# A change to a kernel

A Trainium2 kernel in raw Bass. Each change is traced through the code before it is run; then its result is given, and at the end why.

## The inputs

The reference program's inputs, by name, type and shape:

~~~text
r_dense_features: float32 [512, 128]
ids: int32 [512, 26]
tbl_0: float32 [12500, 128]
tbl_1: float32 [1250, 128]
tbl_2: float32 [125000, 128]
tbl_3: float32 [1250, 128]
tbl_4: float32 [12500, 128]
tbl_5: float32 [12500, 128]
tbl_6: float32 [1000, 128]
tbl_7: float32 [1250, 128]
tbl_8: float32 [1250, 128]
tbl_9: float32 [1250, 128]
tbl_10: float32 [12500, 128]
tbl_11: float32 [1250, 128]
tbl_12: float32 [1000, 128]
tbl_13: float32 [1000, 128]
tbl_14: float32 [1250, 128]
tbl_15: float32 [12500, 128]
tbl_16: float32 [1250, 128]
tbl_17: float32 [1000, 128]
tbl_18: float32 [12500, 128]
tbl_19: float32 [1250, 128]
tbl_20: float32 [1000, 128]
tbl_21: float32 [1250, 128]
tbl_22: float32 [1000, 128]
tbl_23: float32 [1250, 128]
tbl_24: float32 [1000, 128]
tbl_25: float32 [12500, 128]
W_top1: float32 [607, 512]
b_top1: float32 [512]
W_top2: float32 [512, 256]
b_top2: float32 [256]
W_top3: float32 [256, 1]
~~~

## The kernel

This version passes the check below.

~~~python
from contextlib import ExitStack
import concourse.bass as bass
from concourse import mybir
P = 128
ALU = mybir.AluOpType
ACT = mybir.ActivationFunctionType
F32 = mybir.dt.float32
F32R = mybir.dt.float32r
I32 = mybir.dt.int32
Q = 4
QP = P // Q
LINE = 4
SAMPLES = 4
PARTS = 2
ROWS_A_CHUNK = 125
MOST_CHUNKS = 10
DVE_CHUNKS = {8: (3, 6), 10: (4, 7)}
PICKED = 9
RAW = 3
def dlrm_tower(nc, dense, ids, ids_by_table, tables, W1, b1, W2, b2, W3, out):
    B, D = dense.shape
    F = len(tables)
    N = F + 1
    H1 = W1.shape[1]
    H2 = W2.shape[1]
    TILES = B // P
    M1, M2 = H1 // P, H2 // P
    GROUPS = P // SAMPLES // PARTS
    K = ROWS_A_CHUNK
    chunks_of = [tables[f].shape[0] // K if tables[f].shape[0] % K == 0 else 0 for f in range(F)]
    picked = [f for c in DVE_CHUNKS for f in range(F) if chunks_of[f] == c][:PICKED]
    gathered_tables = [f for f in range(F) if f not in picked]
    A = len(picked)
    assert A == PICKED and max(DVE_CHUNKS) == MOST_CHUNKS and B * 4 <= 2048
    lines = []
    for t in range(TILES):
        features = [1 + f for f in gathered_tables]
        first = LINE - 1 if t == 0 else LINE
        alone = len(features) - (t == TILES - 1)
        lines += [(t, features[:first])]
        lines += [(t, features[i:min(i + LINE, alone)]) for i in range(first, alone, LINE)]
        lines += [(t, features[alone:])] * (t == TILES - 1)
    assert TILES == LINE
    def line_of(t, f):
        return next(k for k, (tile, features) in enumerate(lines) if tile == t and f in features)
    def lines_of(tiles):
        return sum(t < tiles for t, _ in lines)
    HALF_TURN = N // 2
    FOLD_K = 3
    FOLD_I = N // FOLD_K
    FOLD = FOLD_I * HALF_TURN
    WIDE = 2 * QP
    assert D == P and N + Q <= QP and N % 2 == 1 and FOLD_I * FOLD_K == N and FOLD <= P
    assert W1.shape[0] == 2 * D + N * (N - 1) // 2
    def first_pair_row(j):
        return D + j * N - j * (j + 1) // 2
    def runs(features):
        found, i = [], 0
        while i < len(features):
            step = features[i + 1] - features[i] if i + 1 < len(features) else 1
            n = 1
            while i + n < len(features) and features[i + n] == features[i] + n * step:
                n += 1
            if n == 2 and step > 1 and i + 2 < len(features):
                n, step = 1, 1
            found.append((i, features[i], step, n))
            i += n
        return found
    wrapped = [(j, max(j + HALF_TURN + 1, FOLD_I * k), min(N, FOLD_I * (k + 1)) - max(j + HALF_TURN + 1, FOLD_I * k))
               for j in range(HALF_TURN) for k in range(FOLD_K) if FOLD_I * (k + 1) > j + HALF_TURN + 1]
    W_PAIR_LOADS = N - 1 + len(wrapped) + 1
    def first_phase():
        line = 0
        yield "ids", 0
        yield "ids", 1
        for i in range(A):
            yield "pick", i
            if i + 2 < A:
                yield "ids", i + 2
            if i == 0:
                yield "turn_dense", 0
            if line < lines_of(2):
                yield "turn", line
                line += 1
    LINES_AMID = (1, 1, 2)
    LINES_BEHIND = (1, 2, 1)
    def later_phases():
        line = min(A, lines_of(2))
        for t in range(TILES):
            while line < lines_of(t + 1):
                yield "turn", line
                line += 1
            amid = LINES_AMID[t] if t < TILES - 1 else 0
            behind = LINES_BEHIND[t] if t < TILES - 1 else 0
            yield "interact", PARTS * t
            if t > 0:
                yield "layer2", t - 1
            yield "interact", PARTS * t + 1
            yield "dense", t
            if t > 0:
                yield "layer3", t - 1
            for _ in range(amid):
                yield "turn", line
                line += 1
            yield "fold", FOLD_K * t
            yield "fold", FOLD_K * t + 1
            yield "layer1", FOLD_K * t
            yield "fold", FOLD_K * t + 2
            yield "layer1", FOLD_K * t + 1
            yield "layer1", FOLD_K * t + 2
            for _ in range(behind):
                yield "turn", line
                line += 1
        yield "layer2", TILES - 1
        yield "layer3", TILES - 1
    order = [*first_phase(), *later_phases()]
    def before(what, work):
        return sum(w == what for w, _ in order[:order.index(work)])
    pick_copied_by = ["act" if i % 2 else "dve" for i in range(A)]
    with ExitStack() as ctx:
        def sb(name, shape, dt=F32):
            return ctx.enter_context(nc.sbuf_tensor(name, shape, dt))
        def psum(name, shape):
            return ctx.enter_context(nc.psum_tensor(name, shape, F32))
        def sem(name):
            return ctx.enter_context(nc.semaphore(name))
        ids_sb = sb("ids_sb", [P, TILES, F], I32)
        ids_by_row = sb("ids_by_row", [F, B], I32)
        ids_round = sb("ids_round", [P, B], F32R)
        ident_round = sb("ident_round", [P, P], F32R)
        dense_sb = sb("dense_sb", [P, TILES, D])
        dense_turned = sb("dense_turned", [P, TILES, P])
        rows = sb("rows", [P, 2, F - A, D])
        raw = sb("raw", [K, RAW, MOST_CHUNKS, D])
        high = sb("high", [K, RAW, MOST_CHUNKS, D], F32R)
        low = sb("low", [K, RAW, MOST_CHUNKS, D], F32R)
        onehot = sb("onehot", [K, 2, MOST_CHUNKS, B], F32R)
        row_of = {c: sb(f"row_of_{c}", [K, c]) for c in DVE_CHUNKS}
        minus_row_of = {c: sb(f"minus_row_of_{c}", [K, c]) for c in DVE_CHUNKS}
        turned = sb("turned", [P, TILES, P, N])
        z = sb("z", [P, N, WIDE])
        folded = sb("folded", [P, N, HALF_TURN])
        pairs = sb("pairs", [P, FOLD_K, P])
        ident = sb("ident", [P, P])
        w_pairs = sb("w_pairs", [FOLD + 1, FOLD_K, H1])
        w_dense = sb("w_dense", [P, 2, H1])
        w2 = sb("w2", [P, M1, H2])
        w3 = sb("w3", [P, M2])
        bias2 = sb("bias2", [P, M2])
        h1 = sb("h1", [P, M1, P])
        h2 = sb("h2", [P, M2, P])
        y = sb("y", [1, B])
        ps_turn = [psum(f"ps_turn{i}", [P, LINE, P]) for i in range(2)]
        ps_pairs = psum("ps_pairs", [P, QP, QP])
        ps_mlp = [psum(f"ps_mlp{i}", [P, LINE, P]) for i in range(2)]
        ps_out = psum("ps_out", [P, LINE, P])
        ps_fold_bank = psum("ps_fold", [P, LINE, P])
        ps_fold = ps_fold_bank[0:FOLD, 0:FOLD_K, :]
        ps_h1 = [ps_mlp[m // 2][:, m % 2, :] for m in range(M1)]
        ps_h2 = [ps_out[:, 0, :], ps_fold_bank[:, FOLD_K, :]]
        ps_y = ps_out[0:1, 1, :]
        ps_picked = ps_mlp
        ps_ids_dve = [ps_pairs[:, i * QP // 2:(i + 1) * QP // 2, :].rearrange("p g j -> p (g j)") for i in range(2)]
        ps_ids_act = [ps[:, :, :].rearrange("p t b -> p (t b)") for ps in (ps_out, ps_fold_bank)]
        ids0_loaded = sem("ids0_loaded")
        ids_loaded = sem("ids_loaded")
        dense_loaded = sem("dense_loaded")
        ident_zeroed = sem("ident_zeroed")
        constants_ready = sem("constants_ready")
        gathered = [sem(f"gathered_{k}") for k in range(len(lines))]
        raw_loaded = [sem(f"raw_loaded_{i}") for i in range(RAW)]
        w_pairs_loaded = sem("w_pairs_loaded")
        w_dense_loaded = sem("w_dense_loaded")
        w_dense_summed = sem("w_dense_summed")
        w2_loaded = sem("w2_loaded")
        small_loaded = sem("small_loaded")
        ids_by_row_loaded = sem("ids_by_row_loaded")
        ids_cleared = sem("ids_cleared")
        ids_rounded = sem("ids_rounded")
        ident_rounded = sem("ident_rounded")
        ids_ps = sem("ids_ps")
        high_ready = sem("high_ready")
        low_ready = sem("low_ready")
        onehot_dve = sem("onehot_dve")
        distance_act = sem("distance_act")
        onehot_act = sem("onehot_act")
        picked_ps = sem("picked_ps")
        picked_act = sem("picked_act")
        picked_dve = sem("picked_dve")
        turned_ps = sem("turned_ps")
        turned_act = sem("turned_act")
        pairs_ps = sem("pairs_ps")
        squares_ready = sem("squares_ready")
        z_ready = sem("z_ready")
        folded_act = sem("folded_act")
        fold_ps = sem("fold_ps")
        pairs_act = sem("pairs_act")
        ones_ready = sem("ones_ready")
        h1_ps = sem("h1_ps")
        h1_act = sem("h1_act")
        h1_dve = sem("h1_dve")
        h2_ps = sem("h2_ps")
        h2_act = sem("h2_act")
        h2_dve = sem("h2_dve")
        y_ps = sem("y_ps")
        y_ready = sem("y_ready")
        y_stored = sem("y_stored")
        def wait_picks(eng, n):
            for who, copied in (("act", picked_act), ("dve", picked_dve)):
                if who in pick_copied_by[:n]:
                    eng.wait_ge(copied, pick_copied_by[:n].count(who))
        def wait_lines(eng, n):
            eng.wait_ge(turned_act, 1 + n)
        def line_bank(k):
            return ps_turn[(k + 1) % 2]
        def copy_turned(copy, k):
            t, features = lines[k]
            for i, f, step, n in runs(features):
                last = copy(turned[:, t, :, f:f + step * (n - 1) + 1:step],
                            line_bank(k)[:, i:i + n, :].rearrange("d n b -> d b n"))
            return last
        def copy_picked(copy, i):
            return copy(turned[:, :, :, 1 + picked[i]], ps_picked[i % 2][:, :, :])
        def diagonals(k):
            return bass.AP(z, k * FOLD_I * (WIDE + 1) + 1, [[N * WIDE, P], [WIDE + 1, FOLD_I], [1, HALF_TURN]])
        block = ctx.enter_context(nc.Block())
        @block.sync
        def _(sp):
            def load_raw(i):
                if i >= RAW:
                    sp.wait_ge(low_ready, i - RAW + 1)
                whole = K // 16 * 16
                c = chunks_of[picked[i]]
                table = tables[picked[i]].rearrange("(p c) d -> p c d", c=c)
                for p0, p1 in ((0, whole), (whole, K)):
                    sp.dma_start(raw[p0:p1, i % RAW, 0:c, :], table[p0:p1]).then_inc(raw_loaded[i % RAW], 16)
            def load_w_pairs(i):
                k, r = divmod(i, FOLD_I)
                n = min(HALF_TURN, N - 1 - i)
                sp.dma_start(w_pairs[r * HALF_TURN:r * HALF_TURN + n, k, :],
                             W1[first_pair_row(i):first_pair_row(i) + n, :]).then_inc(w_pairs_loaded, 16)
            def load_w_wrapped(j, i, n):
                k, r = divmod(i, FOLD_I)
                p0 = r * HALF_TURN + N - 1 - (i - j)
                p1 = p0 + (HALF_TURN - 1) * (n - 1) + 1
                r0 = first_pair_row(j) + i - j - 1
                sp.dma_start(w_pairs[p0:p1:HALF_TURN - 1, k, :], W1[r0:r0 + n, :]).then_inc(w_pairs_loaded, 16)
            sp.dma_start(ids_sb[:, 0, :], ids[0:P, :]).then_inc(ids0_loaded, 16)
            sp.dma_start(ids_by_row[:, :], ids_by_table[:, :]).then_inc(ids_by_row_loaded, 16)
            load_raw(0)
            sp.dma_start(ids_sb[:, 1:TILES, :],
                         ids[P:B, :].rearrange("(t p) f -> p t f", p=P)).then_inc(ids_loaded, 16)
            load_raw(1)
            sp.dma_start(dense_sb[:, :, :], dense.rearrange("(t p) d -> p t d", p=P)).then_inc(dense_loaded, 16)
            load_raw(2)
            for i in range(RAW, A):
                load_raw(i)
                if i == RAW:
                    sp.dma_start(w_dense[:, 0, :], W1[0:D, :]).then_inc(w_dense_loaded, 16)
                    sp.dma_start(w_dense[:, 1, :], W1[W1.shape[0] - D:W1.shape[0], :]).then_inc(w_dense_loaded, 16)
                    sp.dma_start(w2[:, :, :], W2.rearrange("(k p) n -> p k n", p=P)).then_inc(w2_loaded, 16)
                if i == RAW + 1:
                    for j in range(FOLD_I):
                        load_w_pairs(j)
                if i == RAW + 2:
                    for j in range(FOLD_I, 2 * FOLD_I):
                        load_w_pairs(j)
                if i == RAW + 3:
                    for j in range(2 * FOLD_I, N - 1):
                        load_w_pairs(j)
            for j, i, n in wrapped:
                load_w_wrapped(j, i, n)
            sp.dma_start(w_pairs[FOLD:FOLD + 1, 0, :], b1.rearrange("(o n) -> o n", o=1)).then_inc(w_pairs_loaded, 16)
            with nc.allow_non_contiguous_dma(reason="biases and the last weights, one value per partition"):
                sp.dma_start(bias2[:, :], b2.rearrange("(m p) -> p m", p=P)).then_inc(small_loaded, 16)
                sp.dma_start(w3[:, :], W3.rearrange("(m p) o -> p (m o)", p=P)).then_inc(small_loaded, 16)
            sp.wait_ge(y_ready, TILES)
            sp.dma_start(out.rearrange("b o -> o b"), y[:, :]).then_inc(y_stored, 16)
            sp.wait_ge(y_stored, 16)
        @block.gpsimd
        def _(pool):
            nc.gpsimd.memset(ident[:, :], 0.0).then_inc(ident_zeroed, 1)
            pool.wait_ge(ident_zeroed, 1)
            nc.gpsimd.affine_select(out=ident[:, :], in_=ident[:, :], compare_op=ALU.not_equal, fill=1.0,
                                    base=0, pattern=[[-1, P]], channel_multiplier=1).then_inc(constants_ready, 1)
            for c in DVE_CHUNKS:
                nc.gpsimd.iota(row_of[c][:, :], [[1, c]], base=0, channel_multiplier=c,
                               allow_small_or_imprecise_dtypes=True).then_inc(constants_ready, 1)
                nc.gpsimd.iota(minus_row_of[c][:, :], [[-1, c]], base=0, channel_multiplier=-c,
                               allow_small_or_imprecise_dtypes=True).then_inc(constants_ready, 1)
            for t in range(TILES):
                if t == 0:
                    pool.wait_ge(ids0_loaded, 16)
                if t == 1:
                    pool.wait_ge(ids_loaded, 16)
                if t >= 2:
                    pool.wait_ge(turned_ps, 1 + lines_of(t - 1))
                for i, f in enumerate(gathered_tables):
                    pool.indirect_dma_start(
                        rows[:, t % 2, i, :], None, tables[f],
                        bass.IndirectOffsetOnAxis(ids_sb[:, t, f:f + 1], 0),
                    ).then_inc(gathered[line_of(t, 1 + f)], 16)
        @block.tensor
        def _(pe):
            def spread_ids(i):
                if i == 0:
                    pe.wait_ge(ident_rounded, 1)
                    pe.wait_ge(ids_rounded, 1)
                if i >= 2:
                    pe.wait_ge(onehot_dve, 2 * (i - 1))
                    pe.wait_ge(onehot_act, i - 1)
                one = ident_round[:, picked[i]:picked[i] + 1].to_broadcast([P, P])
                for ps_ids in (ps_ids_dve, ps_ids_act):
                    mm = pe.matmul(ps_ids[i % 2], one, ids_round[:, :], start=True, stop=True)
                mm.then_inc(ids_ps, 1)
            def pick(i):
                c_all = chunks_of[picked[i]]
                c_first, c_dve = DVE_CHUNKS[c_all]
                if i >= 2:
                    wait_picks(pe, i - 1)
                pe.wait_ge(high_ready, i + 1)
                for part in (high, low):
                    if part is low:
                        pe.wait_ge(low_ready, i + 1)
                    for c in range(c_all):
                        if c == 0:
                            pe.wait_ge(onehot_dve, 2 * i + 1)
                        elif c == c_first:
                            pe.wait_ge(onehot_dve, 2 * i + 2)
                        elif c == c_dve:
                            pe.wait_ge(onehot_act, i + 1)
                        mm = pe.matmul(ps_picked[i % 2][:, :, :].rearrange("d t b -> d (t b)"), part[:, i % RAW, c, :],
                                       onehot[:, i % 2, c, :],
                                       start=(c == 0 and part is high), stop=(c == c_all - 1 and part is low))
                mm.then_inc(picked_ps, 1)
            def turn_dense():
                pe.wait_ge(constants_ready, 1)
                pe.wait_ge(dense_loaded, 16)
                for t in range(TILES):
                    mm = pe.transpose(ps_turn[0][:, t, :], dense_sb[:, t, :], ident[:, :])
                mm.then_inc(turned_ps, 1)
            def turn(k):
                t, features = lines[k]
                pe.wait_ge(gathered[k], 16 * len(features))
                if k >= 1:
                    wait_lines(pe, k - 1)
                for i, f in enumerate(features):
                    mm = pe.transpose(line_bank(k)[:, i, :],
                                      rows[:, t % 2, gathered_tables.index(f - 1), :], ident[:, :])
                mm.then_inc(turned_ps, 1)
            def interact(u):
                t, part = divmod(u, PARTS)
                if part == 0:
                    if t == 0:
                        wait_picks(pe, A)
                        pe.wait_ge(ones_ready, 1)
                    wait_lines(pe, lines_of(t + 1))
                    if t >= 1:
                        pe.wait_ge(z_ready, FOLD_K * t)
                for g in range(part * GROUPS, (part + 1) * GROUPS):
                    for s in range(SAMPLES):
                        one = turned[:, t, QP * s + g, :]
                        mm = pe.matmul(ps_pairs[QP * s:QP * s + N, g, 0:N], one, one, start=True, stop=True)
                if part == PARTS - 1:
                    mm.then_inc(pairs_ps, 1)
            def layer1_dense(t):
                if t == 0:
                    pe.wait_ge(w_dense_summed, 1)
                else:
                    pe.wait_ge(h1_act, t)
                    pe.wait_ge(h1_dve, t)
                for m in range(M1):
                    pe.matmul(ps_h1[m], w_dense[:, 0, m * P:m * P + P], dense_turned[:, t, :],
                              start=(m % 2 == 0), stop=False, skip_group_check=True)
            def fold(f):
                if f % FOLD_K == 0 and f > 0:
                    pe.wait_ge(h2_dve, f // FOLD_K)
                pe.wait_ge(folded_act, f + 1)
                part = folded[:, f % FOLD_K * FOLD_I:(f % FOLD_K + 1) * FOLD_I, :]
                pe.transpose(ps_fold[:, f % FOLD_K, :], part.rearrange("b i d -> b (i d)"), ident[:, :]).then_inc(fold_ps, 1)
            def layer1(f):
                if f == 0:
                    pe.wait_ge(w_pairs_loaded, 16 * W_PAIR_LOADS)
                pe.wait_ge(pairs_act, f + 1)
                k = f % FOLD_K
                rows_in = FOLD + (k == 0)
                for m in range(M1):
                    mm = pe.matmul(ps_h1[m], w_pairs[0:rows_in, k, m * P:m * P + P], pairs[0:rows_in, k, :],
                                   start=False, stop=(k == FOLD_K - 1), skip_group_check=True)
                    if k == FOLD_K - 1 and m % 2 == 1:
                        mm.then_inc(h1_ps, 1)
            def layer2(t):
                if t == 0:
                    pe.wait_ge(w2_loaded, 16)
                else:
                    pe.wait_ge(y_ready, t)
                half = M1 // 2
                for k0 in (0, half):
                    if k0 == 0:
                        pe.wait_ge(h1_act, t + 1)
                    else:
                        pe.wait_ge(h1_dve, t + 1)
                    for m in range(M2):
                        for k in range(k0, k0 + half):
                            mm = pe.matmul(ps_h2[m], w2[:, k, m * P:m * P + P], h1[:, k, :],
                                           start=(k == 0), stop=(k == M1 - 1))
                        if k == M1 - 1:
                            mm.then_inc(h2_ps, 1)
            def layer3(t):
                if t == 0:
                    pe.wait_ge(small_loaded, 32)
                pe.wait_ge(h2_act, t + 1)
                for k in range(M2):
                    if k == 1:
                        pe.wait_ge(h2_dve, t + 1)
                    mm = pe.matmul(ps_y, w3[:, k:k + 1], h2[:, k, :],
                                   start=(k == 0), stop=(k == M2 - 1))
                mm.then_inc(y_ps, 1)
            for what, n in order:
                if what == "turn_dense":
                    turn_dense()
                elif what == "ids":
                    spread_ids(n)
                elif what == "pick":
                    pick(n)
                elif what == "turn":
                    turn(n)
                elif what == "interact":
                    interact(n)
                elif what == "dense":
                    layer1_dense(n)
                elif what == "fold":
                    fold(n)
                elif what == "layer1":
                    layer1(n)
                elif what == "layer2":
                    layer2(n)
                else:
                    layer3(n)
        @block.scalar
        def _(act):
            def copy(dst, src):
                return nc.scalar.activation(dst, src, ACT.Copy)
            def split_high(i):
                act.wait_ge(raw_loaded[i % RAW], 32 * (i // RAW + 1))
                if i >= RAW:
                    act.wait_ge(picked_ps, i - RAW + 1)
                c = chunks_of[picked[i]]
                copy(high[:, i % RAW, 0:c, :], raw[:, i % RAW, 0:c, :]).then_inc(high_ready, 1)
            def onehot_rest(i):
                act.wait_ge(ids_ps, i + 1)
                if i >= 2:
                    act.wait_ge(picked_ps, i - 1)
                c_all = chunks_of[picked[i]]
                c_dve = DVE_CHUNKS[c_all][-1]
                for c in range(c_dve, c_all):
                    last = nc.scalar.activation(onehot[:, i % 2, c, :], ps_ids_act[i % 2][0:K, :],
                                                ACT.Abs, bias=minus_row_of[c_all][:, c:c + 1])
                last.then_inc(distance_act, 1)
                act.wait_ge(distance_act, i + 1)
                part = onehot[:, i % 2, c_dve:c_all, :]
                nc.scalar.activation(part, part.bitcast(F32), ACT.Relu, bias=1.0, scale=-1.0).then_inc(onehot_act, 1)
            act.wait_ge(constants_ready, 1 + 2 * len(DVE_CHUNKS))
            copy(ident_round[:, :], ident[:, :]).then_inc(ident_rounded, 1)
            onehot_rest(0)
            split_high(0)
            split_high(1)
            for what, n in order:
                if what == "turn_dense":
                    act.wait_ge(turned_ps, 1)
                    copy(dense_turned[:, :, :], ps_turn[0][:, :, :])
                    copy(turned[:, :, :, 0], ps_turn[0][:, :, :]).then_inc(turned_act, 1)
                elif what == "pick":
                    if n + 1 < A:
                        onehot_rest(n + 1)
                    if n + 2 < A:
                        split_high(n + 2)
                    if pick_copied_by[n] == "act":
                        act.wait_ge(picked_ps, n + 1)
                        copy_picked(copy, n).then_inc(picked_act, 1)
                elif what == "turn":
                    act.wait_ge(turned_ps, n + 2)
                    copy_turned(copy, n).then_inc(turned_act, 1)
                elif what == "fold":
                    k = n % FOLD_K
                    act.wait_ge(z_ready, n + 1)
                    if n >= FOLD_K:
                        act.wait_ge(fold_ps, n - FOLD_K + 1)
                    copy(folded[:, k * FOLD_I:(k + 1) * FOLD_I, :], diagonals(k)).then_inc(folded_act, 1)
                    act.wait_ge(fold_ps, n + 1)
                    copy(pairs[0:FOLD, k, :], ps_fold[:, k, :]).then_inc(pairs_act, 1)
                elif what == "layer1" and n % FOLD_K == FOLD_K - 1:
                    t = n // FOLD_K
                    act.wait_ge(h1_ps, 2 * t + 1)
                    nc.scalar.activation(h1[:, 0:M1 // 2, :], ps_mlp[0][:, 0:M1 // 2, :], ACT.Relu).then_inc(h1_act, 1)
                elif what == "layer2":
                    if n == 0:
                        act.wait_ge(small_loaded, 32)
                    act.wait_ge(h2_ps, M2 * n + 1)
                    nc.scalar.activation(h2[:, 0, :], ps_h2[0], ACT.Relu, bias=bias2[:, 0:1]).then_inc(h2_act, 1)
        @block.vector
        def _(dve):
            def copy(dst, src):
                return nc.vector.tensor_copy(dst, src)
            def split_low(i):
                dve.wait_ge(high_ready, i + 1)
                if i >= RAW:
                    dve.wait_ge(picked_ps, i - RAW + 1)
                c = chunks_of[picked[i]]
                nc.vector.tensor_tensor(low[:, i % RAW, 0:c, :], raw[:, i % RAW, 0:c, :],
                                        high[:, i % RAW, 0:c, :].bitcast(F32), ALU.subtract).then_inc(low_ready, 1)
            def onehot_first(i):
                dve.wait_ge(ids_ps, i + 1)
                if i >= 2:
                    dve.wait_ge(picked_ps, i - 1)
                c_all = chunks_of[picked[i]]
                c0 = 0
                for c1 in DVE_CHUNKS[c_all]:
                    n = [K, c1 - c0, B]
                    nc.vector.tensor_tensor(onehot[:, i % 2, c0:c1, :],
                                            ps_ids_dve[i % 2][0:K, :].unsqueeze(1).to_broadcast(n),
                                            row_of[c_all][:, c0:c1].unsqueeze(2).to_broadcast(n),
                                            ALU.is_equal).then_inc(onehot_dve, 1)
                    c0 = c1
            nc.vector.memset(ids_round[:, :].bitcast(F32), 0.0).then_inc(ids_cleared, 1)
            nc.vector.memset(pairs[P - QP:P, 0, :], 1.0).then_inc(ones_ready, 1)
            dve.wait_ge(ids_cleared, 1)
            dve.wait_ge(ids_by_row_loaded, 16)
            copy(ids_round[0:F, :], ids_by_row[:, :]).then_inc(ids_rounded, 1)
            dve.wait_ge(constants_ready, 1 + 2 * len(DVE_CHUNKS))
            onehot_first(0)
            split_low(0)
            for what, n in order:
                if what == "pick":
                    if n + 1 < A:
                        onehot_first(n + 1)
                        split_low(n + 1)
                    if pick_copied_by[n] == "dve":
                        dve.wait_ge(picked_ps, n + 1)
                        copy_picked(copy, n).then_inc(picked_dve, 1)
                    if n == A - 1:
                        dve.wait_ge(w_dense_loaded, 32)
                        nc.vector.tensor_tensor(w_dense[:, 0, :], w_dense[:, 0, :], w_dense[:, 1, :],
                                                ALU.add).then_inc(w_dense_summed, 1)
                elif what == "interact" and n % PARTS == PARTS - 1:
                    t = n // PARTS
                    dve.wait_ge(pairs_ps, t + 1)
                    if t:
                        dve.wait_ge(folded_act, FOLD_K * t)
                    for k in range(FOLD_K):
                        i0, i1 = k * FOLD_I, (k + 1) * FOLD_I
                        again = max(i0, N - HALF_TURN)
                        squares = nc.vector.transpose(z[:, i0:i1, 0:QP],
                                                      ps_pairs[:, :, i0:i1].rearrange("p g j -> p j g"))
                        if again < i1:
                            squares.then_inc(squares_ready, 1)
                            dve.wait_ge(squares_ready, t * (FOLD_K - 1) + k)
                            nc.vector.transpose(z[:, again:i1, N:N + QP],
                                                ps_pairs[:, :, again:i1].rearrange("p g j -> p j g"),
                                                ).then_inc(z_ready, 1)
                        else:
                            squares.then_inc(z_ready, 1)
                elif what == "layer1" and n % FOLD_K == FOLD_K - 1:
                    dve.wait_ge(h1_ps, 2 * (n // FOLD_K) + 2)
                    nc.vector.tensor_scalar_max(h1[:, M1 // 2:M1, :], ps_mlp[1][:, 0:M1 // 2, :], 0.0).then_inc(h1_dve, 1)
                elif what == "layer2":
                    if n == 0:
                        dve.wait_ge(small_loaded, 32)
                    dve.wait_ge(h2_ps, M2 * n + 2)
                    nc.vector.tensor_scalar(h2[:, 1, :], ps_h2[1], bias2[:, 1:2], 0.0,
                                            ALU.add, ALU.max).then_inc(h2_dve, 1)
                elif what == "layer3":
                    dve.wait_ge(y_ps, n + 1)
                    copy(y[:, n * P:n * P + P], ps_y).then_inc(y_ready, 1)
_TABLES = 26
_INS = (["r_dense_features", "ids"] + [f"tbl_{i}" for i in range(_TABLES)]
        + ["W_top1", "b_top1", "W_top2", "b_top2", "W_top3"])
def kernel(**inputs):
    import numpy as _np
    import concourse.bacc as _bacc
    from concourse import mybir as _mybir
    from concourse.bass_utils import run_bass_kernel_spmd as _run
    nc = _bacc.Bacc("TRN2", target_bir_lowering=False, num_devices=1)
    arrays, args = {}, {}
    for name in _INS:
        a = _np.ascontiguousarray(inputs[name])
        arrays[f"in_{name}_dram"] = a
        args[name] = nc.dram_tensor(f"in_{name}_dram", a.shape, _mybir.dt.from_np(a.dtype), kind="ExternalInput").ap()
    a = _np.ascontiguousarray(_np.asarray(inputs["ids"]).T)
    arrays["in_ids_by_table_dram"] = a
    args["ids_by_table"] = nc.dram_tensor("in_ids_by_table_dram", a.shape, _mybir.dt.from_np(a.dtype),
                                          kind="ExternalInput").ap()
    out = nc.dram_tensor("out_dram", (inputs["ids"].shape[0], 1), _mybir.dt.float32, kind="ExternalOutput").ap()
    dlrm_tower(nc, args["r_dense_features"], args["ids"], args["ids_by_table"], [args[f"tbl_{i}"] for i in range(_TABLES)],
               args["W_top1"], args["b_top1"], args["W_top2"], args["b_top2"], args["W_top3"], out)
    r = _run(nc, [arrays], core_ids=[0])
    return r.results[0]["out_dram"]
~~~

## The check

Each version is built for the chip and then run in the instruction-level simulator with its race detector on. The run must end, and the outputs must be finite and agree with the reference within bounds. A version can fail by a data race, a semaphore race, a deadlock, NaN or inf, wrong values, a read of memory that it has not written, or a refusal by the build. The simulator fills memory that was never written with NaN and refuses most reads of bytes that still belong to an earlier tile.

## Change 1, to the kernel above

~~~diff
--- before.py
+++ after.py
@@ -11,7 +11,7 @@
 QP = P // Q
 LINE = 4
 SAMPLES = 4
-PARTS = 2
+PARTS = 4
 ROWS_A_CHUNK = 125
 MOST_CHUNKS = 10
 DVE_CHUNKS = {8: (3, 6), 10: (4, 7)}
@@ -81,37 +81,50 @@
                 yield "turn_dense", 0
             if line < lines_of(2):
                 yield "turn", line
+                yield "copy_line", line
                 line += 1
-    LINES_AMID = (1, 1, 2)
-    LINES_BEHIND = (1, 2, 1)
+    LINES_WITHIN = ((0, 2, 1), (0, 0, 1), (0, 0, 0), (0, 0, 0))
+    LINES_AMID = (1, 1, 2, 0)
+    LINES_BEHIND = (1, 1, 1, 0)
     def later_phases():
         line = min(A, lines_of(2))
         for t in range(TILES):
             while line < lines_of(t + 1):
                 yield "turn", line
+                yield "copy_line", line
                 line += 1
-            amid = LINES_AMID[t] if t < TILES - 1 else 0
-            behind = LINES_BEHIND[t] if t < TILES - 1 else 0
-            yield "interact", PARTS * t
+            between = [[("dense", t)], [], []]
             if t > 0:
-                yield "layer2", t - 1
-            yield "interact", PARTS * t + 1
-            yield "dense", t
-            if t > 0:
-                yield "layer3", t - 1
-            for _ in range(amid):
+                between = [[("layer2_first", t - 1)], [("layer2_last", t - 1)], [("dense", t), ("layer3", t - 1)]]
+            for part in range(PARTS):
+                yield "interact", PARTS * t + part
+                if part < PARTS - 1:
+                    yield from between[part]
+                    for line in range(line, line + LINES_WITHIN[t][part]):
+                        yield "turn", line
+                        yield "copy_line", line
+                    line += LINES_WITHIN[t][part] > 0
+            yield "folding", FOLD_K * t
+            yield "folding", FOLD_K * t + 1
+            amid = range(line, line + LINES_AMID[t])
+            for line in amid:
                 yield "turn", line
-                line += 1
+            line += len(amid) > 0
             yield "fold", FOLD_K * t
+            for k in amid:
+                yield "copy_line", k
+            yield "folding", FOLD_K * t + 2
             yield "fold", FOLD_K * t + 1
             yield "layer1", FOLD_K * t
             yield "fold", FOLD_K * t + 2
             yield "layer1", FOLD_K * t + 1
             yield "layer1", FOLD_K * t + 2
-            for _ in range(behind):
+            for line in range(line, line + LINES_BEHIND[t]):
                 yield "turn", line
-                line += 1
-        yield "layer2", TILES - 1
+                yield "copy_line", line
+            line += LINES_BEHIND[t] > 0
+        yield "layer2_first", TILES - 1
+        yield "layer2_last", TILES - 1
         yield "layer3", TILES - 1
     order = [*first_phase(), *later_phases()]
     def before(what, work):
@@ -155,7 +168,7 @@
         ps_mlp = [psum(f"ps_mlp{i}", [P, LINE, P]) for i in range(2)]
         ps_out = psum("ps_out", [P, LINE, P])
         ps_fold_bank = psum("ps_fold", [P, LINE, P])
-        ps_fold = ps_fold_bank[0:FOLD, 0:FOLD_K, :]
+        ps_fold = [ps_fold_bank[0:FOLD, 0, :], ps_out[0:FOLD, 2, :], ps_fold_bank[0:FOLD, 1, :]]
         ps_h1 = [ps_mlp[m // 2][:, m % 2, :] for m in range(M1)]
         ps_h2 = [ps_out[:, 0, :], ps_fold_bank[:, FOLD_K, :]]
         ps_y = ps_out[0:1, 1, :]
@@ -375,9 +388,13 @@
             def fold(f):
                 if f % FOLD_K == 0 and f > 0:
                     pe.wait_ge(h2_dve, f // FOLD_K)
+                if f % FOLD_K == 1 and f > 1:
+                    pe.wait_ge(y_ready, f // FOLD_K)
+                if f % FOLD_K == 2:
+                    pe.wait_ge(pairs_act, f - 1)
                 pe.wait_ge(folded_act, f + 1)
                 part = folded[:, f % FOLD_K * FOLD_I:(f % FOLD_K + 1) * FOLD_I, :]
-                pe.transpose(ps_fold[:, f % FOLD_K, :], part.rearrange("b i d -> b (i d)"), ident[:, :]).then_inc(fold_ps, 1)
+                pe.transpose(ps_fold[f % FOLD_K], part.rearrange("b i d -> b (i d)"), ident[:, :]).then_inc(fold_ps, 1)
             def layer1(f):
                 if f == 0:
                     pe.wait_ge(w_pairs_loaded, 16 * W_PAIR_LOADS)
@@ -389,23 +406,22 @@
                                    start=False, stop=(k == FOLD_K - 1), skip_group_check=True)
                     if k == FOLD_K - 1 and m % 2 == 1:
                         mm.then_inc(h1_ps, 1)
-            def layer2(t):
+            def layer2_first(t):
                 if t == 0:
                     pe.wait_ge(w2_loaded, 16)
                 else:
                     pe.wait_ge(y_ready, t)
-                half = M1 // 2
-                for k0 in (0, half):
-                    if k0 == 0:
-                        pe.wait_ge(h1_act, t + 1)
-                    else:
-                        pe.wait_ge(h1_dve, t + 1)
-                    for m in range(M2):
-                        for k in range(k0, k0 + half):
-                            mm = pe.matmul(ps_h2[m], w2[:, k, m * P:m * P + P], h1[:, k, :],
-                                           start=(k == 0), stop=(k == M1 - 1))
-                        if k == M1 - 1:
-                            mm.then_inc(h2_ps, 1)
+                pe.wait_ge(h1_act, t + 1)
+                for m in range(M2):
+                    for k in range(M1 // 2):
+                        pe.matmul(ps_h2[m], w2[:, k, m * P:m * P + P], h1[:, k, :], start=(k == 0), stop=False)
+            def layer2_last(t):
+                pe.wait_ge(h1_dve, t + 1)
+                for m in range(M2):
+                    for k in range(M1 // 2, M1):
+                        mm = pe.matmul(ps_h2[m], w2[:, k, m * P:m * P + P], h1[:, k, :],
+                                       start=False, stop=(k == M1 - 1))
+                    mm.then_inc(h2_ps, 1)
             def layer3(t):
                 if t == 0:
                     pe.wait_ge(small_loaded, 32)
@@ -433,9 +449,11 @@
                     fold(n)
                 elif what == "layer1":
                     layer1(n)
-                elif what == "layer2":
-                    layer2(n)
-                else:
+                elif what == "layer2_first":
+                    layer2_first(n)
+                elif what == "layer2_last":
+                    layer2_last(n)
+                elif what == "layer3":
                     layer3(n)
         @block.scalar
         def _(act):
@@ -478,22 +496,24 @@
                     if pick_copied_by[n] == "act":
                         act.wait_ge(picked_ps, n + 1)
                         copy_picked(copy, n).then_inc(picked_act, 1)
-                elif what == "turn":
+                elif what == "copy_line":
                     act.wait_ge(turned_ps, n + 2)
                     copy_turned(copy, n).then_inc(turned_act, 1)
-                elif what == "fold":
+                elif what == "folding":
                     k = n % FOLD_K
                     act.wait_ge(z_ready, n + 1)
                     if n >= FOLD_K:
                         act.wait_ge(fold_ps, n - FOLD_K + 1)
                     copy(folded[:, k * FOLD_I:(k + 1) * FOLD_I, :], diagonals(k)).then_inc(folded_act, 1)
+                elif what == "fold":
+                    k = n % FOLD_K
                     act.wait_ge(fold_ps, n + 1)
-                    copy(pairs[0:FOLD, k, :], ps_fold[:, k, :]).then_inc(pairs_act, 1)
+                    copy(pairs[0:FOLD, k, :], ps_fold[k]).then_inc(pairs_act, 1)
                 elif what == "layer1" and n % FOLD_K == FOLD_K - 1:
                     t = n // FOLD_K
                     act.wait_ge(h1_ps, 2 * t + 1)
                     nc.scalar.activation(h1[:, 0:M1 // 2, :], ps_mlp[0][:, 0:M1 // 2, :], ACT.Relu).then_inc(h1_act, 1)
-                elif what == "layer2":
+                elif what == "layer2_last":
                     if n == 0:
                         act.wait_ge(small_loaded, 32)
                     act.wait_ge(h2_ps, M2 * n + 1)
@@ -563,7 +583,7 @@
                 elif what == "layer1" and n % FOLD_K == FOLD_K - 1:
                     dve.wait_ge(h1_ps, 2 * (n // FOLD_K) + 2)
                     nc.vector.tensor_scalar_max(h1[:, M1 // 2:M1, :], ps_mlp[1][:, 0:M1 // 2, :], 0.0).then_inc(h1_dve, 1)
-                elif what == "layer2":
+                elif what == "layer2_last":
                     if n == 0:
                         dve.wait_ge(small_loaded, 32)
                     dve.wait_ge(h2_ps, M2 * n + 2)
~~~

### Trace

1. The diff, hunk by hunk.
- `PARTS` goes from 2 to 4, so `GROUPS` = 128//4//4 = 8.
- `order` is rewritten: `copy_line` is split from `turn`, `folding` from `fold`, and `layer2` becomes `layer2_first` and `layer2_last`. `LINES_WITHIN` is added and the other line tables change.
- `ps_fold` becomes three views: slot 0 of `ps_fold_bank`, slot 2 of `ps_out`, slot 1 of `ps_fold_bank`.
- `fold` gains waits on `y_ready` and `pairs_act`.
- The tensor, scalar and vector dispatchers take the new names.

2. Line counts. With 26 tables and 9 picked, 17 are gathered.
- Tile 0 gives groups 3,4,4,4,2. Tiles 1 and 2 give 4,4,4,4,1. Tile 3 has `alone` = 16 and gives 4,4,4,4,1. That is 5 lines per tile, 20 in all, with `lines_of(2)` = 10.
- `first_phase` turns lines 0 to 8, so `later_phases` starts at 9.

3. Does the reuse of `line` as loop variable skip or repeat a line?
- t=0: part 0 runs an empty range and adds False, leaving 9. Part 1 yields 9 and 10, leaves `line` at 10, then adds 1 to give 11. Part 2 yields 11, next 12. Amid yields 12, behind yields 13, next 14.
- t=1: within yields 14, amid 15, behind 16, next 17.
- t=2: amid yields 17 and 18, behind 19, next 20. t=3 yields none.
- Every line 0 to 19 appears once, in order. The tile's own lines are there in time: `lines_of(2)` = 10 ≤ 14 at t=1, 15 ≤ 17 at t=2, 20 at t=3.

4. Could two turns before their copies overrun a `ps_turn` bank? The case is 17 and 18 at t=2.
- `turn(17)` waits `turned_act` ≥ 17, which is dense plus lines 0..15. `turn(18)` waits 18, so line 16 is copied too; scalar copied it behind tile 1.
- Line 17 uses `ps_turn[0]` and line 18 `ps_turn[1]`. Line 18 is written in another bank. `turn(19)` waits 19, so line 17 has left bank 0.
- Scalar copies 17 after its `fold` 6 work, and the tensor engine's `fold(6)` does not wait for that copy, so there is no cycle.

5. Gathers issued earlier relative to turns: can they deadlock or overwrite `rows`? Tile 2 gathers wait `turned_ps` ≥ 6, which is dense and lines 0..4. Line 10 is turned long after these. Tile 3 gathers wait 11, meaning lines through 9; line 15 is the first user and line 9 comes at t=0. `rows` slots are freed by those same counts.

6. `interact` with four parts. Parts cover g 0..7, 8..15, 16..23, 24..31, so all 32 groups are written. Part 3 alone increments `pairs_ps`, and vector uses the same `n % PARTS == PARTS - 1`. Part 0 waits `z_ready` ≥ 3t, so `ps_pairs` is free before tile t overwrites it. The vector waits, `squares_ready` at 2t+k and `folded_act` at 3t, keep their counts.

7. The early `folding`. Scalar order is folding 3t, folding 3t+1, fold 3t, amid copies, folding 3t+2, fold 3t+1, fold 3t+2.
- Increments of `folded_act` and `pairs_act` still come in numeric order. For n=4, folding waits `fold_ps` ≥ 2, so `fold(1)` has read the slice being replaced. For n=11 it waits 9.
- Folding 3t+2 waits only on earlier folds and on `z_ready`. The tensor engine's `fold(3t+1)` needs `folded_act` ≥ 3t+2, posted before scalar blocks on `fold_ps`. No cycle appears.

8. The old ordering kept a fold's write away from scalar's read of the previous fold because folding 1 came after pairs 0. That is gone; does a bank collision follow?
- `fold(3t+1)` can run during the scalar copy of fold 3t, but it writes `ps_out` while scalar reads `ps_fold_bank`.
- `fold(3t+2)` returns to `ps_fold_bank`: `pe.wait_ge(pairs_act, f - 1)` is 1 for f=2, 4 for f=5, 10 for f=11, each meaning that pairs 3t is copied.
- It may overlap scalar's copy of fold 3t+1, which reads `ps_out`. The banks differ, as the Trainium skill asks in its PSUM page.
- The next tile's fold 0 follows `layer1(3t+2)`, which waited `pairs_act` ≥ 3t+3.

9. `ps_out` now has a third tenant; who else reads it? Vector reads `ps_y` and scalar reads `ps_h2[0]`.
- `fold(4)` waits `y_ready` ≥ 1, posted by vector's copy of tile 0; `fold(10)` waits 3. `layer3(t-1)` had already waited `h2_act` ≥ t.
- At t=0, `fold(1)` could meet scalar's onehot reads of `ps_ids_act`. Each `pick` waited `onehot_act` ≥ i+1, and the picks precede in tensor program order.
- Next writer: `layer2_first(t)` comes after `layer1(3t+1)`, whose `pairs_act` wait covers scalar's read of slot 2.
- For `ps_fold_bank`, vector's read of `ps_h2[1]` is closed by `h2_dve` ≥ t in fold 0.

10. Does splitting `layer2` let some start flag clear its open sums?
- `layer2_first` starts a group in `ps_out` slot 0 and one in `ps_fold_bank` slot 3. Before `layer2_last` only `interact(4t+1)` runs, in `ps_pairs`; `LINES_WITHIN[t][0]` is 0 everywhere.
- `dense`, `layer3` and the folds come later. For tile 3 the halves are adjacent. `ps_y`'s start clears bits of a bank whose h2 group is complete and, by `h2_act`, already read.
- `layer2_last` increments `h2_ps` once per m, so scalar's 2n+1 and vector's 2n+2 still match m=0 and m=1.

11. `h1` and `ps_mlp`. `layer1_dense(t)` waits `h1_act` ≥ t and `h1_dve` ≥ t, so both readers have left the two banks. At t=0 it follows `interact(0)`, which waited all nine picks. `h1` is rewritten only after `h1_ps` of tile t, later in tensor order than `layer2_last(t-1)`. `dense(0)` waits `w_dense_summed`, posted by vector at pick 8.

12. Vector order for t>0 is now layer2_last(t-1), layer3(t-1), then interact. Its y copy waits `y_ps` from `layer3`, which needs `h2_dve`, already posted by vector. The tensor engine needs nothing from the transposes before part 3. `fold(3t+1)`'s `y_ready` is posted ahead of the transposes that feed it. Scalar's `h2` work waits `h2_ps` before any folding of that tile. All waits point backwards.

13. Names and operands. Every tensor kind except `folding` and `copy_line` has a branch, and the final `elif what == "layer3"` keeps those two from reaching `layer3`. The new views are 117 by 128 fp32 starting at partition 0, so transpose outputs and copy shapes match. SBUF and PSUM allocation is unchanged at 8 banks.

14. Weighing. No fault was found. The riskiest new access is `fold(3t+1)` writing into `ps_out` beside `ps_y` and `ps_h2[0]`; it is closed by `pe.wait_ge(y_ready, f // FOLD_K)`, with `pe.wait_ge(pairs_act, f - 1)` closing the return to `ps_fold_bank`. The forecast is a pass, with leftover doubt on an unnoticed bank overlap.

Verdict before the run: it passes the check (chance of passing: 90 in 100).

### Result

The version passed the check. It also gave the right result on a Trainium2 chip.

## Why change 1 passed

A near version failed with a data race:

~~~text
PsumBankConflict: PSUM bank conflict (core 0): PE WRITE(ps_fold) and the earlier Activation READ(ps_fold) both use PSUM bank 7, partitions 0-31, and nothing orders them: the earlier instruction is Activation instruction #68 and engine PE is only synchronized with Activation instructions through #67.
Prior Instruction I-1561 : ACT Activation wait:S[fold_ps]>=1 out=[dt.float32@pairs_set:[[384, 117], [1, 128]]] in=[dt.float32@ps_fold_set:[[512, 117], [1, 128]], 0, 1, 0] func=ActivationFunctionType.Copy  update:S[pairs_act]++1
[cut]
~~~

From that version to this one:

~~~diff
--- before.py
+++ after.py
@@ -169,5 +169,5 @@
         ps_out = psum("ps_out", [P, LINE, P])
         ps_fold_bank = psum("ps_fold", [P, LINE, P])
-        ps_fold = ps_fold_bank[0:FOLD, 0:FOLD_K, :]
+        ps_fold = [ps_fold_bank[0:FOLD, 0, :], ps_out[0:FOLD, 2, :], ps_fold_bank[0:FOLD, 1, :]]
         ps_h1 = [ps_mlp[m // 2][:, m % 2, :] for m in range(M1)]
         ps_h2 = [ps_out[:, 0, :], ps_fold_bank[:, FOLD_K, :]]
@@ -389,7 +389,11 @@
                 if f % FOLD_K == 0 and f > 0:
                     pe.wait_ge(h2_dve, f // FOLD_K)
+                if f % FOLD_K == 1 and f > 1:
+                    pe.wait_ge(y_ready, f // FOLD_K)
+                if f % FOLD_K == 2:
+                    pe.wait_ge(pairs_act, f - 1)
                 pe.wait_ge(folded_act, f + 1)
                 part = folded[:, f % FOLD_K * FOLD_I:(f % FOLD_K + 1) * FOLD_I, :]
-                pe.transpose(ps_fold[:, f % FOLD_K, :], part.rearrange("b i d -> b (i d)"), ident[:, :]).then_inc(fold_ps, 1)
+                pe.transpose(ps_fold[f % FOLD_K], part.rearrange("b i d -> b (i d)"), ident[:, :]).then_inc(fold_ps, 1)
             def layer1(f):
                 if f == 0:
@@ -505,5 +509,5 @@
                     k = n % FOLD_K
                     act.wait_ge(fold_ps, n + 1)
-                    copy(pairs[0:FOLD, k, :], ps_fold[:, k, :]).then_inc(pairs_act, 1)
+                    copy(pairs[0:FOLD, k, :], ps_fold[k]).then_inc(pairs_act, 1)
                 elif what == "layer1" and n % FOLD_K == FOLD_K - 1:
                     t = n // FOLD_K
~~~

The weak place is the split of `folding` from `fold`. In the passing kernel scalar issued the `pairs` copy of fold 0 before the `folded` copy of fold 1. So `pe.wait_ge(folded_act, f + 1)` in `fold(1)` also implied that the earlier PSUM read had ended. Now scalar runs folding 0, folding 1, then fold 0, so `folded_act` reaches 2 without that copy.

The near version kept every fold slot in `ps_fold_bank`. Its message names the earlier read: the copy waiting `fold_ps` >= 1 that updates `pairs_act`, instruction #68, with PE synchronized only through #67. The writing instruction is cut; it is likely the transpose of `fold(1)`.

Here the second entry of `ps_fold`, `ps_out[0:FOLD, 2, :]`, moves that write to another bank. `pe.wait_ge(y_ready, f // FOLD_K)` keeps the same write of later tiles (`f > 1`) off vector's read of `ps_y`. `fold(2)` returns to bank 7 with `pe.wait_ge(pairs_act, f - 1)`, 1 for f=2. Folding 2 stands behind that copy on scalar, so `folded_act` >= 3 covers it too. The new list is thus the deciding change.

The rule is from the PSUM skill page and the message: two engines on one bank and quadrant need an order, even at different columns.

The trace in hindsight. The forecast was right. Step 8 decided it: it saw that the old scalar order was gone, asked whether a bank collision follows, and closed it by the `ps_out` slot and the `pairs_act` wait. Step 9 closed the new tenancy of `ps_out` with `y_ready`, and step 3 recounts correctly to lines 0 to 19, each once. The closing doubt about an unnoticed bank overlap is settled: the checker found none, and the chip run separately gave the right result. No step rested on left-out lines.

To carry over. When a copy that feeds TensorE is moved ahead of an evacuation copy on the same engine, check whether its semaphore had also been ordering the PSUM read. If it had, the next write needs another bank or quadrant, or an order behind that read, such as its own wait.
